# A change to a kernel

A Trainium2 kernel in raw Bass. Each change is traced through the code before it is run; then its result is given, and at the end why.

## The inputs

The reference program's inputs, by name, type and shape:

~~~text
x: float32 [6250, 96]
src: int32 [100000]
dst: int32 [100000]
edge_attr_4: float32 [100000, 4]
L0_gnn_W: float32 [96, 96]
L0_gnn_b: float32 [96]
L1_gnn_W_node: float32 [96, 96]
L1_gnn_b_node: float32 [96]
L1_gnn_g_node: float32 [96]
L1_gnn_beta_node: float32 [96]
L1_gnn_W_edge: float32 [4, 96]
L1_gnn_b_edge: float32 [96]
L1_gnn_g_edge: float32 [96]
L1_gnn_beta_edge: float32 [96]
L1_gnn_W_msg: float32 [288, 96]
L1_gnn_b_msg: float32 [96]
L1_gnn_g_msg: float32 [96]
L1_gnn_beta_msg: float32 [96]
L2_gnn_Wl1: float32 [96, 96]
L2_gnn_bl1: float32 [96]
L2_gnn_Wr1: float32 [96, 96]
L2_gnn_Wl2: float32 [96, 96]
L2_gnn_bl2: float32 [96]
L2_gnn_Wr2: float32 [96, 96]
L3_gnn_W1l: float32 [96, 96]
L3_gnn_b1: float32 [96]
L3_gnn_W1r: float32 [96, 96]
L3_gnn_W2l: float32 [96, 96]
L3_gnn_b2: float32 [96]
L3_gnn_W2r: float32 [96, 96]
~~~

## The kernel

This version passes the check below. Parts that the changes do not touch are left out, as marked.

~~~python
import math
from contextlib import ExitStack
import numpy as np
import concourse.bass as bass
from concourse import mybir
P = 128
F = 96
CH = 4
TE = CH * P
RING = 4
GT = 7
GC = GT * P
EDGE_DIM = 4
# ... lines 14 to 17 left out
PARTS = 3
AK = PARTS * PARTS * EDGE_DIM
SLOTS = 4
PACK = 4
REPEAT = 1024
NOW = 2
BATCH = 8
MATRICES = ["W0", "W_node", "W_src", "W_dst", "W_ef"]
BIAS = {"W0": 0}
CONVS = 4
COLUMNS = ["b_node", "g_node", "beta_node", "b_edge", "g_edge", "beta_edge", "b_msg", "g_msg", "beta_msg"]
# ... lines 29 to 36 left out
def wait(eng, semaphore, value):
    if not (isinstance(value, int) and value <= 0):
        eng.wait_ge(semaphore, value)
class Chain:
    def __init__(self, eng, semaphore):
        self.eng, self.semaphore, self.base, self.n = eng, semaphore, 0, 0
    def do(self, instruction):
# ... lines 44 to 50 stand in the diff
    ALU = mybir.AluOpType
    ACT = mybir.ActivationFunctionType
    X = mybir.AxisListType.X
    n_nodes = x_in.shape[0]
    ET = edge_tiles(n_edges)
    EI = ET // RING
    EP = ET * TE
    NT = node_tiles(n_nodes)
# ... lines 59 to 63 left out
    CN = EP // P
    CB = math.ceil(CN / P)
    assert CN <= P * HC
    EXT = joints(n_edges)
    KB = NT + EXT
    JOBS = EXT + NT
    assert n_nodes < NP and EXT == 2 and TE <= 2048 and JOBS == 51 and SLOTS == 4
    PARTS_F = PARTS * F
    PACKS = math.ceil(NT / PACK)
    SCATTERS = math.ceil(n_edges / P)
    EARLY = ET * NOW
# ... lines 75 to 81 left out
    with ctx:
        def sb(name, shape, t=f32):
            return ctx.enter_context(nc.sbuf_tensor(name, shape, t))
        def dram(name, shape, t=f32):
            return nc.dram_tensor(name, shape, t, kind="Internal").ap()
        def sem(name):
            return ctx.enter_context(nc.semaphore(name))
        def ring_sems(name):
            return [sem(f"{name}{s}") for s in range(RING)]
        def sems(suffix, names):
            return {n: sem(f"{n}_{suffix}") for n in names.split()}
        relu_table = dram("relu_table", [NP, F])
# ... lines 94 to 100 stand in the diff
        adj = adj_all[0:CELLS, :].rearrange("(t p c) a -> t p (c a)", p=P, c=KB * P)
# ... lines 102 to 112 left out
        gather_table = [relu_table, src_table]
        ident = sb("ident", [P, P])
        ones = sb("ones", [P, P])
        W = {n: sb(f"m_{n}", [F, F]) for n in MATRICES if n not in BIAS}
        W.update({n: sb(f"m_{n}", [F + 1, F]) for n in BIAS})
        col = {n: sb(f"c_{n}", [F, 1]) for n in COLUMNS}
        w_edge = sb("w_edge", [AK, F])
        w_edge_parts = sb("w_edge_parts", [AK, F], bf16)
        w_ef_scaled = sb("w_ef_scaled", [F, F])
# ... lines 122 to 135 left out
        def parts_of(tensor):
            used = [0]
            def part(parts, width):
                used[0] += width
                assert used[0] <= tensor.shape[1], (used[0], tensor.shape)
                return tensor[0:parts, used[0] - width:used[0]]
            return part
        HALF_GROUPS = NG // 2
        ring = parts_of(area)
        src_rows = ring(P, RING * CH * F).rearrange("p (s c f) -> p s c f", s=RING, c=CH)
        sum_ring = ring(F, RING * TE)
# ... lines 147 to 153 stand in the diff
        dump = sb("dump", [F, GC])
        relu_dump = sb("relu_dump", [F, TE])
        second = sb("second", [P, 7680])
        early = sb("early", [P, KB * PARTS_F // 2])
# ... lines 158 to 176 left out
        attr_bf = [first(P, EP * EDGE_DIM // P // 2).bitcast(bf16) for _ in range(PARTS)]
        split = parts_of(second)
# ... lines 179 to 185 stand in the diff
        counts, chunk_f, chunk_i = setup(P, NT), setup(P, NT), setup(P, NT).bitcast(i32)
        within, up_to, shift = setup(P, NT), setup(P, NT), setup(P, P)
# ... lines 188 to 191 left out
        starts = setup(P, CN // 2).bitcast(bf16)
        running = setup(1, CN)
# ... lines 194 to 202 stand in the diff
        joint_row, joint_block = sb("joint_row", [P, ET]), sb("joint_block", [P, EXT])
        joint_low, joint_tile = sb("joint_low", [P, EXT], i32), sb("joint_tile", [P, EXT], i32)
# ... lines 205 to 210 left out
        copies_ring = sb("copies_ring", [P, RING, NOW], f16)
# ... lines 212 to 219 left out
        one_h = sb("one_h", [P, 1], f16)
# ... lines 221 to 237 left out
        s_ef, t_ef = sb("s_ef", [F, 1]), sb("t_ef", [F, 1])
        s_nd, t_nd = sb("s_nd", [F, 1]), sb("t_nd", [F, 1])
        s_mg, t_mg = sb("s_mg", [F, 1]), sb("t_mg", [F, 1])
        msg_bias = sb("msg_bias", [F, 1])
# ... lines 242 to 258 left out
        def bank(b, parts=P, width=512):
            return ps[0:parts, b, 0:width]
# ... lines 261 to 270 left out
        weights_landed, x_landed = sem("weights_landed"), sem("x_landed")
        cols_landed, seq_landed = sem("cols_landed"), sem("seq_landed")
        pool_step, consts_made = sem("pool_step"), sem("consts_made")
        dve_step = sem("dve_step")
        flag_made = sem("flag_made")
        attr_in_landed, w_split = sem("attr_in_landed"), sem("w_split")
# ... lines 277 to 283 stand in the diff
            sem("lasts_landed"), sem("hot_made"), sem("lasts_counted"), sem("counts_kept"), sem("lasts_summed"),
            sem("chunk_found"))
        rows_landed = [sem(f"rows_landed{h}") for h in range(math.ceil(NG / 2))]
        summed_up_to, shifted, deg_made, prefix_summed = (
            sem("summed_up_to"), sem("shifted"), sem("deg_made"), sem("prefix_summed"))
# ... lines 289 to 297 stand in the diff
        ends_landed = [sem(f"ends_landed{b}") for b in range(2)]
# ... lines 299 to 305 stand in the diff
                for p, kind in enumerate(PASSES)]
        node = [sems(f"n{p}", "copied mixed normed kept taken"
                     + {SOFT: " prepared turned turned2 copied2 src_made src_kept dst_made dst_kept dst_stored stored nh_made"
                              " nh_kept nh_squared"}.get(kind, ""))
                for p, kind in enumerate(PASSES)]
        cells_in_landed, cells_made, joint_cells_made = sem("cells_in_landed"), sem("cells_made"), sem("joint_cells_made")
        keys_turned, keys_kept, keys_stored = sem("keys_turned"), sem("keys_kept"), sem("keys_stored")
        keys_landed = [sem(f"keys_landed{h}") for h in range(RING // 2)]
        zeros_made, adj_cleared, marked, redirected, adj_made = (
            sem("zeros_made"), sem("adj_cleared"), sem("marked"), sem("redirected"), sem("adj_made"))
        constants_kept = sem("constants_kept")
        late_redirected = sem("late_redirected")
        late_made, adj_ready = [sem(f"late_made{b}") for b in range(2)], sem("adj_ready")
        joint_landed, links_landed, linked = sem("joint_landed"), sem("links_landed"), sem("linked")
        held = sem("held")
        elsewhere_made = sem("elsewhere_made")
        slot_landed = [sem(f"slot_landed{s}") for s in range(SLOTS)]
        out_landed = [sem(f"out_landed{b}") for b in range(2)]
        conv = sems("conv", "summed_up reduced extended joined posted turned evicted projected zkept split kept centred rooted"
                            " floored expd")
        def two_back(base, k):
            return base + (max(k - 1, 0) if isinstance(k, int) else k - 1)
        def pack_end(base, g):
# ... lines 329 to 333 left out
        def over_tiles(eng, lead, lag=None):
            lead(0, 0)
            for s in range(RING):
                lead((s + 1) // RING, (s + 1) % RING)
                if lag:
                    lag(0, s)
            with eng.Fori(1, EI - 1) as u:
                for s in range(RING):
                    lead(u + (s + 1) // RING, (s + 1) % RING)
                    if lag:
                        lag(u, s)
            for s in range(RING):
                if s + 1 < RING:
# ... lines 347 to 352 stand in the diff
            elif not isinstance(u, int) or u:
                step(u - 1, RING - 1)
        def over_groups(eng, lead, lag, last=None, chain=None, steps=0, late=False):
# ... lines 356 to 378 left out
        def over_jobs(step, eng, chain=None, steps=0, jobs=JOBS, head=EXT + 1 + SLOTS):
# ... lines 380 to 423 left out
        def _(sp):
            sp.dma_start(chunk_last, chunk_last_in).then_inc(lasts_landed, 16)
            sp.dma_start(attr_f, attr_in.rearrange("(p j) -> p j", p=P)).then_inc(attr_in_landed, 16)
            sp.dma_start(x_sb[:, 0:FULL, :], x_in[0:FULL * P, :].rearrange("(k p) f -> p k f", p=P)).then_inc(x_landed, 16)
            sp.wait_ge(consts_made, 1)
            sp.dma_start(x_sb[0:REST, FULL, :], x_in[FULL * P:n_nodes, :]).then_inc(x_landed, 16)
            sp.dma_start(w_edge[:, :], w_edge_in).then_inc(attr_in_landed, 16)
            sp.dma_start(seq_now, dst_seq_in[1:1 + EP].rearrange("(p j) -> p j", p=P)).then_inc(seq_landed, 16)
# ... lines 432 to 451 stand in the diff
            sp.dma_start(caps_dram[EP:EP + 1].rearrange("(p j) -> p j", p=1), ones_bf[0:1, 0:1]).then_inc(soft_stored, 16)
# ... lines 453 to 465 left out
            for p, kind in enumerate(PASSES):
# ... lines 467 to 469 left out
                def load(u, h):
                    s = 2 * h
                    use, t, pair = p * EI + u, u * RING + s, u * (RING // 2) + h
                    one = bass.ds(pair, 1)
                    if kind == MESSAGE:
# ... lines 475 to 486 stand in the diff
                                     keys_t[one, :].to_broadcast([P, 2 * TE])).then_inc(keys_landed[h], 16)
                    if kind == SOFT:
                        wait(sp, e["maxed"], t + 2 - RING)
                        sp.dma_start(caps[:, s:s + 2, :].rearrange("p s e -> p (s e)"),
                                     caps_t[one, :].to_broadcast([F, 2 * TE])).then_inc(flags_landed[h], 16)
# ... lines 492 to 502 left out
                if kind == SOFT:
                    sp.wait_ge(zeros_made, 1)
                for h in range(RING // 2):
                    load(0, h)
                if kind == SOFT:
                    for tile in range(EI, JOBS):
                        clear(tile, 0)
                        clear(tile, 1)
# ... lines 511 to 517 stand in the diff
                def store(g):
                    sp.wait_ge(n["src_kept"], g + 1)
# ... lines 520 to 567 left out
        def _(pool):
# ... lines 569 to 608 left out
            for k in range(NT):
                g = k // GT
                rows, at = (search_rows[0], k) if g < HALF_GROUPS else (search_rows[1], k - HALF_GROUPS * GT)
                pool.indirect_dma_start(out=rows[:, at, :], out_offset=None, in_=node_rows_in,
                                        in_offset=bass.IndirectOffsetOnAxis(ap=chunk_i[:, k:k + 1], axis=0))\
                    .then_inc(rows_landed[g // 2], 16)
            for p, kind in enumerate(PASSES):
                e, n = edge[p], node[p]
# ... lines 617 to 650 stand in the diff
                            out=adj_all, out_offset=bass.IndirectOffsetOnAxis(ap=joint_cell[:, i:i + 1], axis=0),
                            in_=one_h[:, :], in_offset=None).then_inc(adj_made, 16)
                def ends_of(g):
                    groups = p * len(range(g % 2, NG, 2)) + g // 2 + 1
                    pool.wait_ge(ends_landed[g % 2], 16 * GT * groups)
                    pool.sem_inc(ends_ready, 1)
                pool.wait_ge(index_made, 1)
                for s in range(RING):
                    pool.wait_ge(sums_stored[s], 16 * EI * (p + 1))
                for g in range(NG):
                    for k in range(g * GT, (g + 1) * GT):
                        wide = 2 * F if kind == SOFT else F
                        pool.indirect_dma_start(out=ends[:, k, 0:wide], out_offset=None,
                                                in_=soft_sums if kind == SOFT else sums,
                                                in_offset=bass.IndirectOffsetOnAxis(ap=end_row[:, k:k + 1], axis=0))\
# ... lines 666 to 669 left out
                if kind == MESSAGE:
                    pool.wait_ge(late_redirected, 2)
                    def batch_done(i):
                        begun = sum(min(BATCH, SCATTERS - EARLY - k * BATCH) for k in range(i % 2, i + 1, 2))
                        pool.wait_ge(late_made[i % 2], 16 * begun)
                        pool.sem_inc(adj_ready, 1)
                    pool.wait_ge(adj_made, 16 * (EARLY + EXT))
                    pool.sem_inc(adj_ready, 1)
                    for i in range(BATCHES):
                        for c in range(i * BATCH, min((i + 1) * BATCH, SCATTERS - EARLY)):
                            pool.indirect_dma_start(
                                out=adj_all, out_offset=bass.IndirectOffsetOnAxis(ap=cell_late[:, c:c + 1], axis=0),
                                in_=copies_late[:, c:c + 1], in_offset=None).then_inc(late_made[i % 2], 16)
# ... lines 683 to 685 left out
                if kind == SOFT:
# ... lines 687 to 689 left out
                    for g in range(NG):
                        pool.wait_ge(n["dst_kept"], g + 1)
                        for k in range(GT):
                            at = dst_row[:, g * GT + k:g * GT + k + 1]
                            pool.indirect_dma_start(out=dst_table, out_offset=bass.IndirectOffsetOnAxis(ap=at, axis=0),
                                                    in_=dg[:, k, :], in_offset=None).then_inc(n["dst_stored"], 16)
        @block.tensor
        def _(pe):
            pe.wait_ge(consts_made, 2)
            pe.wait_ge(hot_made, 1)
            for c in range(HC):
                last = nc.tensor.matmul(bank(0, P, NT), hot_lo[:, :, c], hot_hi[:, :, c], start=c == 0, stop=c == HC - 1)
            last.then_inc(lasts_counted, 1)
            pe.wait_ge(counts_kept, 1)
            nc.tensor.matmul(bank(1, P, NT), tri[:, :], counts, start=True, stop=True)
            nc.tensor.matmul(bank(6, P, NT), ones[:, :], counts, start=True, stop=True).then_inc(lasts_summed, 1)
            pe.wait_ge(starts_made, 1)
            for b in range(CB):
                m = min(P, CN - b * P)
# ... lines 709 to 722 left out
            for p, kind in enumerate(PASSES):
# ... lines 724 to 737 left out
                def score(u, s):
# ... lines 739 to 746 left out
                    for c in range(CH):
                        at = slice(c * P, (c + 1) * P)
# ... lines 749 to 752 left out
                def turn_back(u, s):
                    t = u * RING + s
                    wait(pe, e["summed"], t + 1)
                    wait(pe, e["copied"], t if kind == SOFT else t - 1)
                    for r, b in ((sum_ring, 2), (num_ring, 3)) if kind == SOFT else ((sum_ring, 2 + s % 2),):
                        for c in range(CH):
                            last = nc.tensor.transpose(ps[:, b, c * F:(c + 1) * F],
                                                       r[:, (s * CH + c) * P:(s * CH + c + 1) * P], ident[0:F, 0:F])
                    last.then_inc(e["back"], 1)
                def turn_and_project(u, s):
                    turn(u, s)
                    project(u, s)
                def score_and_turn_back(u, s):
# ... lines 766 to 773 stand in the diff
                      .then_inc(ef_bias_summed, 1)
                    over_tiles(pe, project, score_and_turn_back)
                    turn_back(EI - 1, RING - 1)
                    pe.wait_ge(e["counted"], ET)
                    pe.wait_ge(diags_made, 1)
                    pe.wait_ge(e["copied"], ET)
# ... lines 780 to 839 left out
                nc.tensor.transpose(bank(2 + b, F, P), source, ident[:, :]).then_inc(conv["turned"], 1)
# ... lines 841 to 851 left out
                last.then_inc(conv["turned"], len(pack_tiles(g)))
# ... lines 853 to 860 left out
                last.then_inc(conv["projected"], len(pack_tiles(g)))
# ... lines 862 to 945 left out
        def _(act):
# ... lines 947 to 965 left out
            for p, kind in enumerate(PASSES):
# ... lines 967 to 983 left out
                def copy_back(u, s):
                    use, t = p * EI + u, u * RING + s
                    wait(act, e["back"], t + 1)
                    wait(act, sums_stored[s], use * 16)
                    if kind == SOFT:
                        for half, b in ((0, 2), (1, 3)):
                            last = nc.scalar.activation(out_ring[:, s, :, half * F:(half + 1) * F],
                                                        bank(b, P, CH * F).rearrange("p (c f) -> p c f", f=F), ACT.Copy)
                        last.then_inc(e["copied"], 1)
                        act.wait_ge(e["copied"], t + 1)
                        act.dma_start(soft_sums_t[bass.ds(t, 1), :, :].rearrange("a p n -> (a p) n"),
                                      out_ring[:, s, :, :].rearrange("p c f -> p (c f)")).then_inc(sums_stored[s], 16)
                    else:
                        o = out_ring[:, s, 0:CH // 2, :].rearrange("p c f -> p (c f)")
                        nc.scalar.activation(o, bank(2 + s % 2, P, CH * F), ACT.Copy).then_inc(e["copied"], 1)
                        wait(act, e["copied"], t + 1)
                        act.dma_start(sums_t[bass.ds(t, 1), :, :].rearrange("a p n -> (a p) n"), o).then_inc(sums_stored[s], 16)
                def soften(u, s):
# ... lines 1002 to 1013 left out
                def relu_features(u, s):
                    t = u * RING + s
                    wait(act, e["hid"], t + 1)
                    wait(act, e["turned"], t - 1)
                    nc.scalar.activation(h_ring[:, s % 2, :], bank(6 + s % 2, F), ACT.Relu, bias=col["b_edge"][:, :])\
                      .then_inc(e["hrelu"], 1)
                def relu_message(u, s):
                    t = u * RING + s
                    wait(act, e["turned"], t + 1)
                    relu_and_stats(bank(s % 2, F), bank(s % 2, F), msg_bias[:, :], mg_sum, mg_sq, t, valid_edges(u, s),
# ... lines 1024 to 1031 stand in the diff
                    act.wait_ge(msg_bias_made, 1)
                    over_tiles(act, relu_features, relu_message)
                    copy_back(EI - 1, RING - 1)
                    coef_root(3)
                def root(g):
                    act.wait_ge(var_summed, norms_before(p) + g + 1)
                    nc.scalar.activation(rstd[:, :], rstd[:, :], ACT.Sqrt, bias=eps[:, :], scale=1.0 / F)\
                      .then_inc(rooted, 1)
# ... lines 1040 to 1140 left out
        def _(dve):
# ... lines 1142 to 1147 left out
            dve.wait_ge(lasts_landed, 16)
            chain.do(v.tensor_scalar(bits, chunk_last, 7, None, ALU.arith_shift_right))
# ... lines 1150 to 1164 stand in the diff
            chain.do(v.tensor_copy(total[:, :], bank(6, P, NT)))
            chain.do(v.tensor_tensor_scan(out=below[:, :], data0=total[:, :], data1=total[:, :], initial=0.0,
                                          op0=ALU.add, op1=ALU.bypass))
            chain.do(v.tensor_tensor(below[:, :], below[:, :], total[:, :], ALU.subtract))
# ... lines 1169 to 1176 stand in the diff
            v.tensor_scalar(cap16, flag8, 2.0 * BIG, -BIG, ALU.mult, ALU.add).then_inc(flag_made, 1)
# ... lines 1178 to 1199 left out
            for g in range(NG):
                rows, at = (search_rows[0], g) if g < HALF_GROUPS else (search_rows[1], g - HALF_GROUPS)
# ... lines 1202 to 1242 left out
            dve.wait_ge(index_made, 1)
# ... lines 1244 to 1250 stand in the diff
                spread = lambda t: t.unsqueeze(2).to_broadcast([P, ET, CH])
                chain.do(v.tensor_copy(w0, node_cols))
# ... lines 1253 to 1255 left out
                chain.do(v.tensor_tensor(w1, w1, gap, ALU.mult))
                chain.do(v.tensor_tensor(row, w0, w1, ALU.add))
# ... lines 1258 to 1266 stand in the diff
                chain.do(v.tensor_scalar(joint_tile[:, :], next_cols[:, :], 7, None, ALU.logical_shift_right))
                chain.do(v.scalar_tensor_tensor(joint_at[:, :], joint_tile[:, :], float(P), iota_p[:, :].to_broadcast([P, EXT]),
# ... lines 1269 to 1293 left out
            for p, kind in enumerate(PASSES):
                e, n = edge[p], node[p]
                wait_for_tables(dve, p)
                def start_from_zero():
                    at = RING * TE - 1
# ... lines 1299 to 1302 left out
                def last_of(r, s):
                    at = s * TE - 1 if s else RING * TE - 1
# ... lines 1305 to 1313 left out
                def count_copies(u, s):
# ... lines 1315 to 1317 left out
                    for c in range(CH):
                        around = weigh_ps[:, (CH - 1 - c) * P:(CH - 1 - c) * P + TE]
                        last = v.scalar_tensor_tensor(same[:, c, :], keys[:, s, :], key[:, bass.ds(t * CH + c, 1)].bitcast(f32),
                                                      around, ALU.is_equal, ALU.mult,
                                                      accum_out=copies[:, bass.ds(t * CH + c, 1)])
                    last.then_inc(e["counted"], 1)
                def redirect(u, s):
                    t = u * RING + s
                    dve.wait_ge(e["counted"], t + 1)
                    wait(dve, adj_made, (t - RING + 1) * (16 * NOW))
                    counted = copies[:, bass.ds(t * NOW, NOW)]
                    v.tensor_scalar(is_repeat[:, s, :], counted, float(REPEAT), None, ALU.is_ge)
                    v.tensor_scalar(cell_ring[:, s, :], cell[:, bass.ds(t * NOW, NOW)], 0, None, ALU.bitwise_or)\
                     .then_inc(marked, 1)
                    dve.wait_ge(marked, t + 1)
# ... lines 1333 to 1343 stand in the diff
                    wait(dve, e["squared"] if kind == MESSAGE else e["turned"], t + 1)
                    wait(dve, flags_landed[s // 2], (p * EI + u + 1) * 16)
                    wait(dve, e["back"], t - RING + 1)
                    wait(dve, e["summed"], t)
                    v.tensor_tensor_scan(out=slot(sum_ring, s), data0=flags[:, s, :],
                                         data1=bank(s % 2, F),
                                         initial=last_of(sum_ring, s), op0=ALU.mult, op1=ALU.add).then_inc(e["summed"], 1)
# ... lines 1351 to 1363 left out
                def soft_scan(u, s):
# ... lines 1365 to 1372 left out
                    v.tensor_tensor_scan(out=slot(num_ring, s), data0=bank(DECAY_BANK + b, F), data1=weighted[:, b, :],
                                         initial=last_of(num_ring, s), op0=ALU.mult, op1=ALU.add).then_inc(e["summed"], 1)
                if kind == MESSAGE:
                    dve.wait_ge(edge[0]["squared"], ET)
                    norm_coefs(1, ef_sum[:, :], ef_sq[:, :], n_edges, col["g_edge"], col["beta_edge"], s_ef, t_ef)
                    v.tensor_scalar(w_ef_scaled[:, :], W["W_ef"][:, :], s_ef[:, :], None, ALU.mult).then_inc(ef_coefs_made, 1)
                    dve.wait_ge(node[0]["nh_squared"], NG)
                    norm_coefs(2, nd_sum[:, :], nd_sq[:, :], n_nodes, col["g_node"], col["beta_node"], s_nd, t_nd)
                    dve.wait_ge(ef_bias_summed, 1)
                    v.tensor_tensor(msg_bias[:, :], bank(2, F, 1), col["b_msg"][:, :], ALU.add).then_inc(msg_bias_made, 1)
                start_from_zero()
                if kind == MESSAGE:
                    v.tensor_copy(bank(ROW_NUMBERS), iota_p[:, :].to_broadcast([P, TE])).then_inc(constants_kept, 1)
                    v.tensor_copy(weigh_words, weigh[:, :].bitcast(f32)).then_inc(constants_kept, 1)
                    dve.wait_ge(constants_kept, 2)
# ... lines 1388 to 1394 stand in the diff
                    chain.do(v.tensor_scalar(is_late_repeat, copies[:, EARLY:CN], float(REPEAT), None, ALU.is_ge))
# ... lines 1396 to 1485 left out
                v.tensor_copy(third, left2).then_inc(conv["split"], n)
# ... lines 1487 to 1518 left out
                v.tensor_tensor(result, result, z_sb[:, tiles, :], ALU.add).then_inc(conv["posted"], n)
# ... lines 1520 to 1529 left out
                    v.tensor_reduce(whole[:, b, :], acc, axis=X, op=ALU.add).then_inc(conv["reduced"], 1)
# ... lines 1531 to 1572 left out
def kernel(**inputs):
    import concourse.bacc as bacc
    from concourse.bass_utils import run_bass_kernel_spmd
    a = {k: np.asarray(v) for k, v in inputs.items()}
# ... lines 1577 to 1584 stand in the diff
    convs = [np.concatenate([np.concatenate([a[left].T, a[right].T], 1),
                             np.concatenate([np.zeros((F,), a[bias].dtype), a[bias]])[None]], 0)
# ... lines 1587 to 1593 left out
    next_nodes = np.full((joints(n_edges) * P,), spare, a["dst"].dtype)
    next_nodes[:ep // TE - 1] = node_sequence[TE::TE]
# ... lines 1596 to 1602 stand in the diff
        "dst_before_dram": np.ascontiguousarray(dst_sequence[:-1].reshape(-1, P).T),
# ... lines 1604 to 1610 left out
        "w_edge_dram": np.tile(a["L1_gnn_W_edge"], (PARTS * PARTS, 1)),
# ... lines 1612 to 1621 left out
~~~

## The check

Each version is built for the chip and then run in the instruction-level simulator with its race detector on. The run must end, and the outputs must be finite and agree with the reference within bounds. A version can fail by a data race, a semaphore race, a deadlock, NaN or inf, wrong values, a read of memory that it has not written, or a refusal by the build. The simulator fills memory that was never written with NaN and refuses most reads of bytes that still belong to an earlier tile.

## Change 1, to the kernel above

~~~diff
--- before.py
+++ after.py
@@ -44,7 +44,7 @@
         self.n += 1
         instruction.then_inc(self.semaphore, 1)
         self.eng.wait_ge(self.semaphore, self.base + self.n)
-def build(nc, n_edges, x_in, src_in, chunk_last_in, node_rows_in, dst_cols_in, dst_before_in, dst_seq_in, src_cols_in, node_cols_in, next_row_in,
+def build(nc, n_edges, x_in, chunk_last_in, node_rows_in, dst_cols_in, dst_before_in, dst_seq_in, src_cols_in, node_cols_in, next_row_in,
           next_cols_in, attr_in, w_edge_in, matrices_in, rows_in, convs_in, columns_in, out):
     dt = mybir.dt
     f32, i32, i8, bf16, f16 = dt.float32, dt.int32, dt.int8, dt.bfloat16, dt.float16
@@ -94,7 +94,7 @@
         src_table = dram("src_table", [NP, F])
         dst_table = dram("dst_table", [NP + P, F])
         rank_dram = dram("rank_dram", [EP], i8)
-        attr_parts = dram("attr_parts", [AK, EP], bf16)
+        attr_parts = dram("attr_parts", [PARTS * EDGE_DIM, EP], bf16)
         key_dram = dram("key_dram", [EP])
         CELLS = JOBS * P * KB * P
         adj_all = dram("adj", [CELLS + (RING * NOW + LATE) * P, 1], f16)
@@ -147,7 +147,6 @@
         num_ring = ring(F, RING * TE)
         dst_rows = ring(P, RING * CH * F).rearrange("p (s c f) -> p s c f", s=RING, c=CH)
         out_ring = sb("out_ring", [P, RING, CH, 2 * F])
-        idx_src = [sb(f"idx_src{h}", [P, 2 * CH], i32) for h in range(RING // 2)]
         ranks = sb("ranks", [P, RING, TE], i8)
         flags = sb("flags", [F, RING, TE], i8)
         attr = sb("attr", [AK, RING, TE], bf16)
@@ -179,7 +178,9 @@
         attr_f, attr_rest = split(P, EP * EDGE_DIM // P), split(P, EP * EDGE_DIM // P)
         w_rest = sb("w_rest", [AK, F])
         w_part = [sb(f"w_part{i}", [AK, F], bf16) for i in range(PARTS)]
-        setup = parts_of(early)
+        shared = KB * PARTS_F // 2 - CN
+        src_cols = early[:, shared:].bitcast(i32)
+        setup = parts_of(early[:, 0:shared])
         zeros = setup(P, KB * P // 4).bitcast(f16)
         chunk_last, bits = setup(P, HC).bitcast(i32), setup(P, HC).bitcast(i32)
         last_lo, last_hi = setup(P, HC // 2).bitcast(bf16), setup(P, HC // 2).bitcast(bf16)
@@ -194,9 +195,9 @@
         tri_bf, ones_bf = sb("tri_bf", [P, P], bf16), sb("ones_bf", [P, 1], bf16)
         iota_lo = setup(P, P * HC // 2).bitcast(bf16).rearrange("p (n c) -> p n c", c=HC)
         iota_hi = setup(P, NT * HC // 2).bitcast(bf16).rearrange("p (n c) -> p n c", c=HC)
-        cells = parts_of(early)
+        cells = parts_of(early[:, 0:shared])
         cells(P, KB * P // 4)
-        node_cols, src_cols = cells(P, CN).bitcast(i32), cells(P, CN).bitcast(i32)
+        node_cols, src_block = cells(P, CN).bitcast(i32), cells(P, CN).bitcast(i32)
         node_f, goes_on = cells(P, CN), cells(P, CN)
         key_rows = cells(P, CB * P).rearrange("p (b n) -> p b n", n=P)
         next_row, next_cols = sb("next_row", [P, ET], i32), sb("next_cols", [P, EXT], i32)
@@ -277,7 +278,7 @@
         attr_cast, attr_left = sem("attr_cast"), sem("attr_left")
         soft_stored, later_stored = sem("soft_stored"), sem("later_stored")
         WEIGHTS = len(MATRICES) + len(BIAS) + CONVS + len(COLUMNS)
-        SOFT_STORES, LATER_STORES = 3 + 2 * PARTS * PARTS, 2 + CB
+        SOFT_STORES, LATER_STORES = 3 + 2 * PARTS, 2 + CB
         ranks_summed, ranks_made = sem("ranks_summed"), sem("ranks_made")
         starts_made = sem("starts_made")
         lasts_landed, hot_made, lasts_counted, counts_kept, lasts_summed, chunk_found = (
@@ -289,9 +290,10 @@
         index_made, relu_made = sem("index_made"), sem("relu_made")
         ef_coefs_made, ef_bias_summed, msg_bias_made = sem("ef_coefs_made"), sem("ef_bias_summed"), sem("msg_bias_made")
         diags_made, rows_spread = sem("diags_made"), sem("rows_spread")
-        idx_landed, flags_landed, attr_landed, ranks_landed = [
+        idx_landed = sem("idx_landed")
+        flags_landed, attr_landed, ranks_landed = [
             [sem(f"{name}{h}") for h in range(RING // 2)]
-            for name in ("idx_landed", "flags_landed", "attr_landed", "ranks_landed")]
+            for name in ("flags_landed", "attr_landed", "ranks_landed")]
         src_gathered = ring_sems("src_gathered")
         window_landed = ring_sems("window_landed")
         sums_stored = ring_sems("sums_stored")
@@ -299,7 +301,6 @@
         ends_ready = sem("ends_ready")
         var_summed, rooted = sem("var_summed"), sem("rooted")
         coef_var_made, coef_rooted = sem("coef_var_made"), sem("coef_rooted")
-        dmas_begun = sem("dmas_begun")
         EDGE = "turned summed back copied"
         edge = [sems(f"e{p}", EDGE + {SOFT: " hid hrelu squared maxed scored parted expd weighed wrapped",
                                       MESSAGE: " hid hrelu squared relued placed counted"}[kind])
@@ -347,6 +348,11 @@
                     lead(EI - 1, s + 1)
                 if lag:
                     lag(EI - 1, s)
+        def two_before(step, u, s):
+            if s >= 2:
+                step(u, s - 2)
+            elif not isinstance(u, int) or u:
+                step(u - 1, RING + s - 2)
         def tile_before(step, u, s):
             if s:
                 step(u, s - 1)
@@ -432,20 +438,18 @@
             sp.dma_start(seq_before, dst_seq_in[0:EP].rearrange("(p j) -> p j", p=P)).then_inc(seq_landed, 16)
             sp.dma_start(seq_int, dst_cols_in).then_inc(cols_landed, 16)
             sp.dma_start(before_int, dst_before_in).then_inc(cols_landed, 16)
+            sp.dma_start(src_cols, src_cols_in).then_inc(idx_landed, 16)
             sp.wait_ge(relu_made, 1)
             sp.dma_start(relu_table.rearrange("(k p) f -> p k f", p=P), hidden[:, 0:NT * F].rearrange(
                 "p (k f) -> p k f", f=F)).then_inc(soft_stored, 16)
             for i in range(PARTS):
                 sp.wait_ge(attr_cast, i + 1)
-                for j in range(PARTS):
-                    at = (i * PARTS + j) * EDGE_DIM
-                    sp.dma_start(attr_parts[at:at + EDGE_DIM, :].rearrange("a e -> (a e)").rearrange("(p j) -> p j", p=P),
-                                 attr_bf[i]).then_inc(soft_stored, 16)
+                sp.dma_start(attr_parts[i * EDGE_DIM:(i + 1) * EDGE_DIM, :].rearrange("a e -> (a e)").rearrange("(p j) -> p j", p=P),
+                             attr_bf[i]).then_inc(soft_stored, 16)
             sp.wait_ge(w_split, 1)
-            for i in range(PARTS):
-                for j in range(PARTS):
-                    at = (i * PARTS + j) * EDGE_DIM
-                    sp.dma_start(w_edge_parts[at:at + EDGE_DIM, :], w_part[j][at:at + EDGE_DIM, :]).then_inc(soft_stored, 16)
+            for j in range(PARTS):
+                rows = slice(j * PARTS * EDGE_DIM, (j + 1) * PARTS * EDGE_DIM)
+                sp.dma_start(w_edge_parts[rows, :], w_part[j][rows, :]).then_inc(soft_stored, 16)
             sp.wait_ge(consts_made, 2)
             sp.wait_ge(flag_made, 2)
             sp.dma_start(caps_dram[0:EP].rearrange("(p j) -> p j", p=P), cap16).then_inc(soft_stored, 16)
@@ -475,12 +479,10 @@
                         _, firsts = nc.values_load_multi_w_load_instructions(
                             first_rank[0:1, bass.ds(t * CH, 2 * CH)], engines=[mybir.EngineType.SP], min_val=0, max_val=NP,
                             skip_runtime_bounds_check_because="a count of runs, of which there are NP at most")
-                    wait(sp, src_gathered[s], use * 16 * CH)
-                    wait(sp, src_gathered[s + 1], use * 16 * CH)
-                    sp.dma_start(idx_src[h][:, :], src_in[one, :, :].rearrange("a p c -> (a p) c")).then_inc(idx_landed[h], 16)
                     wait(sp, e["hid"], t + 2 - RING)
                     sp.dma_start(attr[:, s:s + 2, :].rearrange("p s e -> p (s e)"),
-                                 attr_parts[:, bass.ds(t * TE, 2 * TE)]).then_inc(attr_landed[h], 16)
+                                 attr_parts[:, bass.ds(t * TE, 2 * TE)].unsqueeze(0).to_broadcast([PARTS, PARTS * EDGE_DIM, 2 * TE]))\
+                      .then_inc(attr_landed[h], 16)
                     if kind == MESSAGE:
                         wait(sp, e["counted"], t + 2 - RING)
                         sp.dma_start(keys[:, s:s + 2, :].rearrange("p s e -> p (s e)"),
@@ -511,7 +513,6 @@
                     sp.wait_ge(later_stored, 16 * LATER_STORES)
                     sp.wait_ge(deg_made, 1)
                     sp.dma_start(node_cols, node_cols_in).then_inc(cells_in_landed, 16)
-                    sp.dma_start(src_cols, src_cols_in).then_inc(cells_in_landed, 16)
                 with sp.Fori(1, EI) as u:
                     for h in range(RING // 2):
                         load(u, h)
@@ -617,34 +618,32 @@
                 if p == 0:
                     pool.wait_ge(soft_stored, 16 * SOFT_STORES)
                 wait_for_tables(pool, p)
-                def gather(u, s):
-                    use, t = p * EI + u, u * RING + s
-                    wait(pool, idx_landed[s // 2], (use + 1) * 16)
+                def gather(t):
+                    s = t % RING
                     wait(pool, e["turned"], t - RING + 1)
-                    pool.sem_inc(dmas_begun, 1)
-                    for c in range(CH):
-                        pool.indirect_dma_start(out=src_rows[:, s, c, :], out_offset=None, in_=gather_table[p],
-                                                in_offset=bass.IndirectOffsetOnAxis(ap=idx_src[s // 2][:, s % 2 * CH + c:s % 2 * CH + c + 1], axis=0))\
+                    for c in range(t * CH, (t + 1) * CH):
+                        pool.indirect_dma_start(out=src_rows[:, s, c % CH, :], out_offset=None, in_=gather_table[p],
+                                                in_offset=bass.IndirectOffsetOnAxis(ap=src_cols[:, c:c + 1], axis=0))\
                             .then_inc(src_gathered[s], 16)
-                def scatter(u, s):
-                    wait(pool, redirected, u * RING + s + 1)
-                    pool.sem_inc(dmas_begun, 1)
+                def scatter(t):
+                    s = t % RING
+                    pool.wait_ge(redirected, t + 1)
                     for c in range(NOW):
                         pool.indirect_dma_start(
                             out=adj_all, out_offset=bass.IndirectOffsetOnAxis(ap=cell_ring[:, s, c:c + 1], axis=0),
                             in_=copies_ring[:, s, c:c + 1], in_offset=None).then_inc(adj_made, 16)
-                def scatter_of_two_before(u, s):
-                    if s >= 2:
-                        scatter(u, s - 2)
-                    elif not isinstance(u, int) or u:
-                        scatter(u - 1, RING + s - 2)
                 if kind == SOFT:
-                    over_tiles(pool, gather)
+                    pool.wait_ge(idx_landed, 16)
+                    for t in range(ET):
+                        gather(t)
                 else:
                     pool.wait_ge(adj_cleared, 16 * 2 * JOBS)
-                    over_tiles(pool, gather, scatter_of_two_before)
-                    for s in (RING - 2, RING - 1):
-                        scatter(EI - 1, s)
+                    for t in range(ET + 2):
+                        if t < ET:
+                            gather(t)
+                        if t >= 3:
+                            scatter(t - 3)
+                    scatter(ET - 1)
                     pool.wait_ge(joint_cells_made, 1)
                     for i in range(EXT):
                         pool.indirect_dma_start(
@@ -766,8 +765,9 @@
                     score(u, s)
                     tile_before(turn_back, u, s)
                 if kind == SOFT:
-                    over_tiles(pe, turn_and_project, lambda u, s: tile_before(turn_back, u, s))
-                    turn_back(EI - 1, RING - 1)
+                    over_tiles(pe, turn_and_project, lambda u, s: two_before(turn_back, u, s))
+                    for s in (RING - 2, RING - 1):
+                        turn_back(EI - 1, s)
                 elif kind == MESSAGE:
                     pe.wait_ge(ef_coefs_made, 1)
                     nc.tensor.matmul(bank(2, F, 1), W["W_ef"][:, :], t_ef[:, :], start=True, stop=True)\
@@ -1024,8 +1024,9 @@
                                    e["relued"], e["squared"])
                     tile_before(copy_back, u, s)
                 if kind == SOFT:
-                    over_tiles(act, soften, lambda u, s: tile_before(copy_back, u, s))
-                    copy_back(EI - 1, RING - 1)
+                    over_tiles(act, soften, lambda u, s: two_before(copy_back, u, s))
+                    for s in (RING - 2, RING - 1):
+                        copy_back(EI - 1, s)
                 elif kind == MESSAGE:
                     coef_root(1)
                     coef_root(2)
@@ -1150,15 +1151,10 @@
             chain.do(v.tensor_copy(last_hi, bits))
             chain.do(v.tensor_scalar(bits, chunk_last, P - 1, None, ALU.bitwise_and))
             chain.do(v.tensor_copy(last_lo, bits))
-            dve.wait_ge(attr_cast, 1)
-            v.tensor_tensor(attr_rest, attr_f, attr_bf[0], ALU.subtract).then_inc(attr_left, 1)
             dve.wait_ge(consts_made, 2)
             v.tensor_tensor(hot_hi, last_hi.unsqueeze(1).to_broadcast([P, NT, HC]), iota_hi[:, :, :], ALU.is_equal)
             v.tensor_tensor(hot_lo, last_lo.unsqueeze(1).to_broadcast([P, P, HC]), iota_lo[:, :, :], ALU.is_equal)\
              .then_inc(hot_made, 1)
-            dve.wait_ge(attr_cast, 2)
-            dve.wait_ge(attr_left, 1)
-            v.tensor_tensor(attr_rest, attr_rest, attr_bf[1], ALU.subtract).then_inc(attr_left, 1)
             dve.wait_ge(lasts_counted, 1)
             v.tensor_copy(counts, bank(0, P, NT)).then_inc(counts_kept, 1)
             dve.wait_ge(lasts_summed, 1)
@@ -1169,8 +1165,13 @@
             chain.do(v.tensor_tensor(chunk_f, below[:, :], bank(1, P, NT), ALU.add))
             chain.do(v.tensor_scalar(chunk_f, chunk_f, float(CN - 1), None, ALU.min))
             v.tensor_copy(chunk_i, chunk_f).then_inc(chunk_found, 1)
+            dve.wait_ge(attr_cast, 1)
+            v.tensor_tensor(attr_rest, attr_f, attr_bf[0], ALU.subtract).then_inc(attr_left, 1)
             dve.wait_ge(x_landed, 32)
             v.tensor_scalar(h_sb, x_sb[:, :, :], 0.0, MSG_EPS, ALU.max, ALU.add).then_inc(relu_made, 1)
+            dve.wait_ge(attr_cast, 2)
+            dve.wait_ge(attr_left, 1)
+            v.tensor_tensor(attr_rest, attr_rest, attr_bf[1], ALU.subtract).then_inc(attr_left, 1)
             dve.wait_ge(seq_landed, 32)
             v.tensor_tensor(flag8, seq_now, seq_before, ALU.is_equal).then_inc(flag_made, 1)
             dve.wait_ge(flag_made, 1)
@@ -1244,7 +1245,8 @@
             dve.wait_ge(soft_stored, 16 * SOFT_STORES)
             dve.wait_ge(consts_made, 3)
             def cells_of_edges():
-                dve.wait_ge(cells_in_landed, 16 * 4)
+                dve.wait_ge(cells_in_landed, 16 * 3)
+                dve.wait_ge(idx_landed, 16)
                 w0, w1 = node_f, goes_on
                 low, row = node_f.bitcast(i32), goes_on.bitcast(i32)
                 by_tile = lambda t: t.rearrange("p (t c) -> p t c", c=CH)
@@ -1258,9 +1260,9 @@
                 chain.do(v.tensor_scalar(low, row, P - 1, None, ALU.bitwise_and))
                 chain.do(v.tensor_scalar(node_cols, row, 7, None, ALU.logical_shift_right))
                 chain.do(v.tensor_scalar(key[:, :], src_cols, P - 1, None, ALU.bitwise_and))
-                chain.do(v.tensor_scalar(src_cols, src_cols, 7, None, ALU.logical_shift_right))
+                chain.do(v.tensor_scalar(src_block, src_cols, 7, None, ALU.logical_shift_right))
                 chain.do(v.scalar_tensor_tensor(w1, node_cols, float(P), key[:, :], ALU.mult, ALU.add))
-                chain.do(v.scalar_tensor_tensor(node_cols, w1, float(KB), src_cols, ALU.mult, ALU.add))
+                chain.do(v.scalar_tensor_tensor(node_cols, w1, float(KB), src_block, ALU.mult, ALU.add))
                 chain.do(v.scalar_tensor_tensor(cell[:, :], node_cols, 7, low, ALU.logical_shift_left, ALU.bitwise_or))
                 v.tensor_scalar(key[:, :], cell[:, :], 1 << 30, None, ALU.bitwise_or).then_inc(cells_made, 1)
                 chain.do(v.tensor_scalar(joint_low[:, :], next_cols[:, :], P - 1, None, ALU.bitwise_and))
@@ -1333,11 +1335,9 @@
                     v.tensor_scalar(copies_ring[:, s, :], counted, float(REPEAT), None, ALU.min)
                     v.copy_predicated(cell_ring[:, s, :], is_repeat[:, s, :], elsewhere[:, s, :])\
                      .then_inc(redirected, 1)
-                def place_and_count(u, s):
+                def place_and_redirect(u, s):
                     place(u, s)
                     count_copies(u, s)
-                def scan_and_redirect(u, s):
-                    scan(u, s)
                     redirect(u, s)
                 def scan(u, s):
                     t = u * RING + s
@@ -1388,7 +1388,7 @@
                 if kind == SOFT:
                     over_tiles(dve, running_max, soft_scan)
                 elif kind == MESSAGE:
-                    over_tiles(dve, place_and_count, scan_and_redirect)
+                    over_tiles(dve, place_and_redirect, scan)
                     dve.wait_ge(elsewhere_made, 1)
                     for s in range(RING):
                         dve.wait_ge(sums_stored[s], 16 * EI * (p + 1))
@@ -1577,8 +1577,6 @@
     n_edges, ep = a["src"].shape[0], edge_tiles(a["src"].shape[0]) * TE
     def padded(v, fill):
         return np.concatenate([v, np.full((ep - n_edges,), fill, v.dtype)])
-    def by_pair(v):
-        return np.ascontiguousarray(v.reshape(-1, 2 * CH, P).transpose(0, 2, 1))
     w_msg = a["L1_gnn_W_msg"]
     matrices = [a["L0_gnn_W"], a["L1_gnn_W_node"], w_msg[0:F], w_msg[F:2 * F], w_msg[2 * F:3 * F]]
     rows = [a["L0_gnn_b"]]
@@ -1596,7 +1594,6 @@
     dst_sequence = np.concatenate([np.full((1,), -1, a["dst"].dtype), padded(a["dst"], -1)])
     arrays = {
         "x_dram": a["x"],
-        "src_dram": by_pair(padded(a["src"], 0)),
         "chunk_last_dram": np.ascontiguousarray(chunk_last.reshape(HC, P).T),
         "node_rows_dram": node_sequence.reshape(-1, P),
         "dst_columns_dram": np.ascontiguousarray(dst_sequence[1:].reshape(-1, P).T),
~~~

### Trace

1. Hunks in order.
 - `build` loses `src_in`; the host array `"src_dram"` and `by_pair` go too.
 - `attr_parts` shrinks from 36 to 12 rows.
 - `idx_src` goes. `src_cols` takes the last CN columns of `early`; `setup` and `cells` get the first `shared`; `src_block` replaces the old `src_cols` part.
 - `SOFT_STORES` becomes 3+2*PARTS. `idx_landed` becomes one semaphore; `dmas_begun` goes.
 - `two_before` is added, and the SOFT lags of PE and ACT use it.
 - SP loads `src_cols` once, stores 3+3 attribute and weight parts, and loads `attr` from a broadcast source.
 - Pool's `gather` and `scatter` are unrolled.
 - DVE delays the `attr_rest` subtractions, and `redirect` moves from lag to lead.

2. Stores on `soft_stored`. The printed increments are relu_table 1, `attr_parts` 3, `w_edge_parts` 3, caps 2: nine. 3+2*3 = 9, so `pool.wait_ge(soft_stored, 16 * SOFT_STORES)` can be met, and only by all of them.

3. Does the new row order still pair every part with every part? The `attr` source `[3, 12, 1024]` puts attribute part i, dimension a at row 12j+4i+a. The weight rows 12j..12j+11 come from `w_part[j]`. `w_edge_dram` is `np.tile(..., (9, 1))`, so row r holds dimension r%4 = a. All nine products appear once. Closed.

4. Is the broadcast DMA legal? The destination is 36 partitions by 1024 and the source 3 by 12 by 1024 with step 0 outside: 36864 elements each, in the same row-major order. The DMA page of the Trainium skill allows a source to repeat; the slow dimension 3 only cuts the engine count to at most 3. The destination takes its partitions from dim 0 alone. Whether the builder wants equal shapes rather than equal counts is not shown; a small risk of refusal stays open.

5. Space in `early`. JOBS = 51 and EXT = 2 give NT = 49, KB = 51 and 51*288/2 = 7344 columns. The printed parts of `cells` need 1632+4CN+128CB within 7344-CN. `next_nodes` has 256 entries for ET-1 values, and `split` fits 8CN in 7680, so CN is at most 960. CN itself is not printed. For these parts CN = 784 would use 1632+3136+896 = 5664 of 6560; CN = 944 would need 6432 of 6400. The `setup` sum cannot be formed, as lines are left out.

6. Who writes `src_cols` before its first read? SP's DMA increments `idx_landed` by 16; Pool waits 16 before its SOFT gathers, and DVE waits 16 in `cells_of_edges`. The shift now goes to `src_block`, so the indices survive for MESSAGE. Column c as 128 edges matches the old `by_pair` order if `src_cols_in` is laid out like `dst_columns_dram`; its host line is left out.
 `src_block` lies over old `setup` bytes. DVE writes it after `cells_in_landed` 48, whose `node_cols` part SP issues after `later_stored` and `deg_made`. The count 3 fits the four DMAs less the removed one.

7. Later use of `early`. Convolution code in left-out lines may rewrite it. Its input follows MESSAGE, and MESSAGE scans depend on every gather through `src_gathered`. No printed line writes the tail sooner.

8. SP lost the `src_gathered` waits. Is `attr` still safe? Slot pair h is overwritten only after `e["hid"]` reaches t+2-4: for t=4, hid ≥ 2 covers tiles 0 and 1. Across passes, the first MESSAGE load follows SP's `store(g)` waits on `src_kept`, which come after the SOFT projections in PE order. Closed. The new loads' waits do not name `idx_src`, so nothing depends on the removed buffers.

9. SOFT with the longer lag. PE runs turn 0, 1, 2, 3, back 0, turn 4, back 1, and in general turn k+1 then back k-2. The last lags reach tile ET-3, and the tail does ET-2 and ET-1. For u=1, s=0 the step is (0,2); with u=0, s<2 none runs.
 Can it lock? `turn_back(t)` waits `copied` ≥ t, that is copy t-1, which ACT runs after soften t+2; PE has issued turn t+3 by then. Slot reuse needs back t-4 before scan t, and PE issues back t-4 after turn t-1. For t=4: back 0 follows turn 3. No printed cycle; the inner waits of `soften` and `soft_scan` are partly left out. Banks 2 and 3 are still guarded by `copied` ≥ t, so an early transpose cannot overwrite them.

10. Pool in MESSAGE. t=0..2 gathers only; t=3 gathers 3 and scatters 0; t=ET-1 scatters ET-4; t=ET and ET+1 scatter ET-3 and ET-2; then ET-1. Every tile is scattered once, with the same distance of three as before.

11. `redirect` in the lead. DVE runs place, count and redirect of t before scan t-1. redirect 4 waits `adj_made` ≥ 32, scatter 0, which Pool issues after gather 3 (no wait, 3-3=0) and `redirected` ≥ 1. redirect 8 waits scatter 4, after gather 7, which needs `turned` ≥ 4, tiles 0 to 3. Those scores need scans no later than 1, already issued on DVE. No cycle.
 `copies` is ready by `counted` ≥ t+1; `cell_ring` by `marked`.

12. Can the `adj_made` wait be met by other increments? Scatter t-3 may be in flight while redirect t waits for t-4; the skill warns about DMAs sharing a semaphore. The old order also let Pool issue scatter t-3 after gather t, but there scan t came before redirect t, so gather t had landed. That extra cover is gone. SWDGE issue order is not completion order by the skill, so a complaint is possible, though the wait and the in-flight set it faces are similar.

13. `elsewhere` is read in redirect 0 before `dve.wait_ge(elsewhere_made, 1)`. That printed wait also came after the loop earlier; the maker's line is left out. DVE waits for `consts_made` 3 before the passes, so a setup-time write is likely ordered.

14. Delayed subtractions. DVE waits `attr_cast` 1 after the chunk search, and `attr_cast` 2 after `relu_made`. SP waits `relu_made` first and then the casts, so the relu store is not behind the second subtraction. Chunk search needs PE's `lasts_counted` and `lasts_summed`, and not the casts. Could the earlier `h_sb` write hurt `attr_rest`? Formerly the third cast's input had no printed order against `h_sb` either, which argues they are disjoint.

15. Removed `sem_inc(dmas_begun)`: no printed wait names it, and Pool's `dst_kept` wait followed directly by a DMA shows the form is usable.

16. Weighing. No certain fault was found. The riskiest new access is Pool's gather through `src_cols`, closed by `pool.wait_ge(idx_landed, 16)` and the shift into `src_block`. Residual risks are the broadcast shape, the unseen space sum, and the weaker order behind `adj_made`. The forecast is that the version passes.

Verdict before the run: it passes the check (chance of passing: 66 in 100).

### Result

The version failed with a semaphore race.

~~~text
SemaphoreRace: DVE (I-16582) waits for semaphore $222 adj_made >= 32, which can be met by Pool (I-4147) (incremented it to 16), Pool (I-4150) (incremented it to 32) and also by Pool (I-4207) (incremented it to 112), Pool (I-4210) (incremented it to 128): on hardware the wait may pass after either.
~~~

## Trying a fix

Step 12 found this: `redirect(4)` waits `adj_made` >= 32 for scatter 0 (16 and 32). Scatter 3 (112 and 128) needs only `redirected` >= 4, so nothing puts it behind that wait or those increments. Each scatter must follow its predecessor's completion; a Pool wait supplies this without new semaphores.

~~~diff
--- before.py
+++ after.py
@@ -629,4 +629,5 @@
                     s = t % RING
                     pool.wait_ge(redirected, t + 1)
+                    wait(pool, adj_made, t * 16 * NOW)
                     for c in range(NOW):
                         pool.indirect_dma_start(
~~~

Before scatter t, Pool waits for the 32t increments of all earlier scatters; none beyond these is issued, so that wait is exact. Later increments then follow those that `redirect` counts. No lock arises, since the awaited DMAs are already issued and need nothing further. Totals and the final wait are unchanged. The remaining risk is a fault hidden behind this one. Chance of passing: 77 in 100.

The patched version passed the check.

The run confirms that Pool's added wait ends the report; the patched version was not run on a chip. It cures the fault, but with more order than needed: "must follow its predecessor's completion" is too strong, as one semaphore per ring slot would do. Overlap between scatters is given up, and the next gather waits too. "Needs only `redirected` >= 4" is false: gather 6, ahead of scatter 3, also needs `turned` 3, though that covers only tiles 0 to 2, whose gathers Pool issued before scatter 0. "Step 12 found this" says too much: that step named only scatter t-3, here scatter 1, and then let it go.

## Why change 1 failed

The rule that decides is that, where the waiting engine does not already know that the counted DMAs have landed, a DMA's increment which the wait did not count is safe only if it is ordered after that wait or after the increments it counted. The DMA page of the Trainium skill gives the reason: increments of DMAs in flight on one semaphore can stand in for each other.

Before the change, redirect 4 followed scan 4, hence gather 4's full count, and Pool issued gather 4 after scatter 0. By the same page all 16 SWDGE engines post strongly ordered increments, each after that engine's earlier writes, so scatter 0 had landed. This is likely what protected the old wait; the message does not state it. In the failing version only scan 2 comes before redirect 4.

On a chip (not run) DVE could overwrite `copies_ring` slot 0 while an engine still has to read it, storing wrong counts.

The trace in hindsight. Step 12 went wrong in its weighing. It saw that "That extra cover is gone" and cited the shared-semaphore warning, then let it go because "the wait and the in-flight set it faces are similar". That was assumed, not counted. It also put only scatter t-3 in flight; scatters t-3 to t-1 can be.

Listing what DVE had waited for, scan 2 against the former scan 4, would have shown that no other printed wait proved scatter 0 landed; the waits inside `place` and `count_copies` are left out. Step 12's remark that issue order is not completion order also missed that a later SWDGE DMA's full count does cover each engine's earlier writes, which is likely why the old cover was sound.

Step 11 checked the move for deadlock and for the readiness of `copies` and `cell_ring`, but not for which scatters could meet the wait. Step 16 then ranked the `src_cols` gather as riskiest and forecast a pass. The patched version leaves `redirect` in the lead, so the move itself was sound once the count on `adj_made` was made exact.

To carry over. When a ring-slot wait moves earlier on its engine, list for the first reuse which later DMAs on the same semaphore may already be in flight, and whether any wait still ahead of it proves the intended DMA landed. A cumulative count does not prove it while some increment that it does not count is ordered neither after the wait nor after the increments it counts.
